# Stage-1 event order on the tensor engine: placing the degree check and the flag load, and moving the recount into the redo branch

A Trainium2 kernel in raw Bass, reviewed for correctness before it was run.

## The reference

~~~python
import numpy as np
import jax
import jax.numpy as jnp
def _softmax(x, axis=-1):
    return jax.nn.softmax(x, axis=axis)
def _gelu(x):
    return jax.nn.gelu(x, approximate=True)
def _silu(x):
    return jax.nn.silu(x)
def _sigmoid(x):
    return jax.nn.sigmoid(x)
def _layernorm(x, axis=-1, eps=1e-05):
    m = jnp.mean(x, axis=axis, keepdims=True)
    v = jnp.var(x, axis=axis, keepdims=True)
    return (x - m) / jnp.sqrt(v + eps)
def _scatter_add(tgt, idx, src, axis=0):
    return tgt.at[idx].add(src)
def _segment_sum(src, seg, n):
    return jax.ops.segment_sum(src, seg, n)
kernel_name = 'mk_gnn_preln_d1_gnn_r8_fece94'
def setup_inputs(seed: int=0):
    np.random.seed(seed)
    _w = jnp.asarray
    def _rec_inputs():
        import jax
        import jax.numpy as jnp
        _gk = jax.random.key(seed)
        x = -6.415e-05 + 1 * jax.random.normal(jax.random.fold_in(_gk, 1), (1250, 1024), jnp.float32)
        _s = jax.random.randint(jax.random.fold_in(_gk, 2), (20000,), 0, 1250, jnp.int32)
        _d = jax.random.randint(jax.random.fold_in(_gk, 3), (20000,), 0, 1250, jnp.int32)
        _loop = jnp.arange(1250, dtype=jnp.int32)
        src = jnp.concatenate([_s, _d, _loop])
        dst = jnp.concatenate([_d, _s, _loop])
        _o = jnp.argsort(dst, stable=True)
        src = src[_o]
        dst = dst[_o]
        return (x, src, dst)
    x, src, dst = _rec_inputs()
    def _L0_gnn_setup():
        import jax, jax.numpy as jnp
        import numpy as np
        N_NODES = 1250
        N_EDGES = 10000
        D = 1024
        def _sage_sum(h, src, dst, Ws, Wn, b):
            h_neigh = jax.ops.segment_sum(h[src], dst, num_segments=N_NODES)
            return h @ Ws + h_neigh @ Wn + b
        key = jax.random.key(seed)
        ks = jax.random.split(key, 8)
        s = 1.0 / np.sqrt(D)
        x = jax.random.normal(ks[0], (N_NODES, D), dtype=jnp.float32)
        edge_index = jax.random.randint(ks[1], (2, N_EDGES), 0, N_NODES, dtype=jnp.int32)
        Ws1 = jax.random.normal(ks[2], (D, D), dtype=jnp.float32) * s
        Wn1 = jax.random.normal(ks[3], (D, D), dtype=jnp.float32) * s
        b1 = jnp.zeros((D,), dtype=jnp.float32)
        Ws2 = jax.random.normal(ks[4], (D, D), dtype=jnp.float32) * s
        Wn2 = jax.random.normal(ks[5], (D, D), dtype=jnp.float32) * s
        b2 = jnp.zeros((D,), dtype=jnp.float32)
        return {'x': x, 'edge_index': edge_index, 'Ws1': Ws1, 'Wn1': Wn1, 'b1': b1, 'Ws2': Ws2, 'Wn2': Wn2, 'b2': b2}
    _L0_gnn_all = _L0_gnn_setup()
    _L0_gnn_in = {k: v for k, v in _L0_gnn_all.items() if k in ('Ws1', 'Wn1', 'b1', 'Ws2', 'Wn2', 'b2')}
    del _L0_gnn_all
    return {'x': x, 'src': src, 'dst': dst, 'L0_gnn_Ws1': _L0_gnn_in['Ws1'], 'L0_gnn_Wn1': _L0_gnn_in['Wn1'], 'L0_gnn_b1': _L0_gnn_in['b1'], 'L0_gnn_Ws2': _L0_gnn_in['Ws2'], 'L0_gnn_Wn2': _L0_gnn_in['Wn2'], 'L0_gnn_b2': _L0_gnn_in['b2']}
def reference(x, src, dst, L0_gnn_Ws1, L0_gnn_Wn1, L0_gnn_b1, L0_gnn_Ws2, L0_gnn_Wn2, L0_gnn_b2):
    import jax
    import jax.numpy as jnp
    def _L0_gnn_ref(x, edge_index, Ws1, Wn1, b1, Ws2, Wn2, b2):
        import jax, jax.numpy as jnp
        import numpy as np
        N_NODES = 1250
        N_EDGES = 10000
        D = 1024
        def _sage_sum(h, src, dst, Ws, Wn, b):
            h_neigh = jax.ops.segment_sum(h[src], dst, num_segments=N_NODES)
            return h @ Ws + h_neigh @ Wn + b
        src, dst = (edge_index[0], edge_index[1])
        h = _sage_sum(x, src, dst, Ws1, Wn1, b1)
        h = _sage_sum(h, src, dst, Ws2, Wn2, b2)
        return h
    edge_index = jnp.stack([src, dst])
    h = jnp.maximum(_layernorm(x, axis=-1), 0.0)
    x = x + _L0_gnn_ref(h, edge_index, L0_gnn_Ws1, L0_gnn_Wn1, L0_gnn_b1, L0_gnn_Ws2, L0_gnn_Wn2, L0_gnn_b2)
    return x
_drawn_inputs = setup_inputs
def setup_inputs(seed=0):
    import zlib
    import numpy as np
    out = dict(_drawn_inputs(seed))
    spreads = {'L0_gnn_b1': (0.0, 0.8), 'L0_gnn_b2': (0.0, 0.8)}
    factors = {}
    for name, (base, spread) in spreads.items():
        noise = np.random.default_rng([zlib.crc32(name.encode()), seed]).standard_normal(out[name].shape)
        drawn = base * np.exp(spread * noise) if base else spread * noise
        out[name] = jnp.asarray(drawn.astype(out[name].dtype))
    for name, factor in factors.items():
        out[name] = (out[name] * factor).astype(out[name].dtype)
    return out
~~~

## The kernel before

This version passed the check below.

Parts that the change does not touch are left out, as marked.

~~~python
import concourse.bass as bass
from concourse import mybir
from contextlib import ExitStack
F32 = mybir.dt.float32
F32R = mybir.dt.float32r
F16 = mybir.dt.float16
I32 = mybir.dt.int32
ALU = mybir.AluOpType
ACT = mybir.ActivationFunctionType
P = 128
N = 1250
D = 1024
E = 41250
KF = D // P
NT = -(-N // P)
LAST = N - (NT - 1) * P
NPAD = NT * P
HALF = D // 2
HI, LO = 0, 1
PRODUCTS = ((HI, HI), (HI, LO), (LO, HI))
CH = ((0, 416), (416, 416), (832, 418))
WIN = 16
NW = NPAD // WIN
WPT = P // WIN
ROW = 5
ROWX = 16
EROWS = E // ROW
SAMPLE = 3
EP = 125
EPP = E // EP
RPP = EPP // ROW
NSAMP = RPP // SAMPLE
KEY = WIN + 2
ANY = 8
NCOL = NT * WIN
GROUP = 3
NG = -(-NW // GROUP)
HOT = 4
NS = NW // 2
SPW = WPT // 2
SLAB_LAG = 6
EPS = 1e-5
EARLY = 8
LEAD, SPAN = 0, 80
LO_LAG = 8
HOT_AHEAD = 3
KB = KF // 2
MB = NT // 2
ROWS2 = MB * P
LEFT = {1: ((0, 0), (1, 1), ALU.add), 2: ((1, 0), (1, 1), ALU.add), 3: ((0, 0),), 4: ((1, 1),),
        5: ((0, 0), (0, 1), ALU.add), 6: ((1, 0), (0, 0), ALU.subtract), 7: ((0, 1), (1, 1), ALU.subtract)}
RIGHT = {1: ((0, 0), (1, 1), ALU.add), 2: ((0, 0),), 3: ((0, 1), (1, 1), ALU.subtract), 4: ((1, 0), (0, 0), ALU.subtract),
         5: ((1, 1),), 6: ((0, 0), (0, 1), ALU.add), 7: ((1, 0), (1, 1), ALU.add)}
TARGETS = {1: ((0, 0, ALU.add), (1, 1, ALU.add)), 2: ((1, 0, ALU.add), (1, 1, ALU.subtract)),
           3: ((0, 1, ALU.add), (1, 1, ALU.add)), 4: ((0, 0, ALU.add), (1, 0, ALU.add)),
           5: ((0, 0, ALU.subtract), (0, 1, ALU.add)), 6: ((1, 1, ALU.add),), 7: ((0, 0, ALU.add),)}
SEQUENCE = (("s", 3), ("s", 6), ("y", 7), ("s", 7), ("y", 4), ("s", 4), ("y", 1), ("s", 1), ("y", 5), ("s", 5),
            ("y", 2), ("s", 2), ("y", 3), ("y", 6))
STEPS = len(SEQUENCE) * KB
PARTIALS = len(SEQUENCE) * MB
BANKS2 = (6, 7, 0, 1, 2, 3, 4, 5)
PREP = 5
QUARTERS = ((0, 0), (1, 1), (0, 1), (1, 0))
SUMS = (1, 3, 6, 4, 7)
BATCHES = tuple((what, k) for what in ("s", "y") for k in range(KB))
NSUMS = len(BATCHES) * len(SUMS)
PARTS = 2 * (KF - 1) - 1
LOAD_AT = 2
def new_left(p):
    return p == 0 or SEQUENCE[p - 1][1] != SEQUENCE[p][1]
def left_number(p, k):
    return sum(new_left(q) for q in range(p)) * KB - (not new_left(p)) * KB + k
def left_is_sum(p):
    return len(LEFT[SEQUENCE[p][1]]) == 3
def right_is_sum(p):
    return len(RIGHT[SEQUENCE[p][1]]) == 3
def left_sums(p):
    return sum(KB for q in range(p + 1) if new_left(q) and left_is_sum(q))
def right_sums(n):
    return sum(right_is_sum(q // KB) for q in range(n))
def sum_of(n):
    what, m = SEQUENCE[n // KB]
    return BATCHES.index((what, n % KB)) * len(SUMS) + SUMS.index(m)
def prepared(part):
    return [i for i in range(NSUMS) if 1 + i * PARTS // NSUMS == part]
def evictions():
    seen = set()
    for p, (what, m) in enumerate(SEQUENCE):
        blocks = [(what, row, col) for row, col, _ in TARGETS[m]]
        for i in range(MB):
            for row, col, op in TARGETS[m]:
                yield p, i, row, col, op, "ACT" if what == "y" and (what, row, col) not in seen else "DVE"
        seen.update(blocks)
def evicted(engine, g):
    return sum(e[5] == engine and e[0] * MB + e[1] <= g for e in evictions())
def writes_of(what, row, col, i):
    seen, found = {"ACT": 0, "DVE": 0}, []
    for p, j, r, c, _, engine in evictions():
        seen[engine] += 1
        if (SEQUENCE[p][0], r, c, j) == (what, row, col, i):
            found.append((p, engine, seen[engine]))
    return found
def up(size):
    return -(-size // 32) * 32
def rows_of(t):
    return LAST if t == NT - 1 else P
def group_of(w):
    return w // GROUP
def last_of_group(w):
    return w % GROUP == GROUP - 1 or w == NW - 1
def slab_sequence():
    for i in (*range(EARLY, NT - 2), (NT - 2, NT - 1), (NT, NT + 1), *range(NT + 2, 2 * NT - 2)):
        tiles = i if isinstance(i, tuple) else (i,)
        yield from (("y1", tile, k) for k in range(KF) for tile in tiles)
    a, b = 2 * NT - 2, 2 * NT - 1
    yield from (("y1", i, k) for i in (a, b) for k in (5, 6))
    yield from (("y1", i, k) for i in (a, b) for k in (7, 0, 1, 2, 3, 4))
def first_slab(i):
    return 5 if i >= 2 * NT - 2 else 0
def last_slab(i):
    return 4 if i >= 2 * NT - 2 else KF - 1
def stage1_order():
    order, w = [], 0
    for n, slab in enumerate(slab_sequence()):
        order.append(slab)
        while w < NW and LEAD + (group_of(w) + 1) * GROUP * SPAN // NW <= n:
            order.append(("count", w))
            w += 1
    return order[:-12] + [("check",)] + order[-12:]
def y1_ends():
    events = stage1_order()
    return {max(p for p, e in enumerate(events) if e[:2] == ("y1", i)): i for i in range(EARLY, 2 * NT)}
def sync_order():
    ends = y1_ends()
    yield ("windows", EARLY - 1)
    for p, event in enumerate(stage1_order()):
        if event[:2] == ("y1", NT - 1):
            yield ("slab", event[2])
            if event[2] == 2:
                yield ("windows", EARLY)
        if event == ("y1", 2 * NT - 1, 6):
            yield ("w_st", 0)
        if p in ends and ends[p] == NT - 1:
            yield ("windows", EARLY + 1)
def scalar_order():
    ends = y1_ends()
    slabs = [p for p, event in enumerate(stage1_order()) if event[:2] == ("y1", NT - 1)]
    for p, event in enumerate(stage1_order()):
        if p in ends:
            yield ("y1", ends[p])
        if event[0] == "count" and last_of_group(event[1]):
            yield ("count", group_of(event[1]))
        if p - SLAB_LAG in slabs:
            yield ("slab", slabs.index(p - SLAB_LAG))
def vector_order():
    yield from (("hot", u) for u in range(HOT_AHEAD))
    slabs = [p for p, event in enumerate(stage1_order()) if event[:2] == ("y1", NT - 1)]
    for p, event in enumerate(stage1_order()):
        if event[0] == "count" and event[1] % 2 == 0 and event[1] // 2 + HOT_AHEAD < NS:
            yield ("hot", event[1] // 2 + HOT_AHEAD)
        if p - LO_LAG in slabs:
            yield ("slab", slabs.index(p - LO_LAG))
def gnn_kernel(nc, x, src, dst, ws1, wn1, b1, ws2, wn2, b2, out):
    edge_rows = nc.dram_tensor("edge_rows", (EROWS + P + 3, ROWX), F16, kind="Internal").ap()
    y1_dram = nc.dram_tensor("y1_dram", (N, D), F32, kind="Internal").ap()
    sums_dram = nc.dram_tensor("sums_dram", (NSUMS, P, 2, HALF), F32, kind="Internal").ap()
    ctx = ExitStack()
    with ctx:
        base = up(nc.sbuf_base)
        def at(name, shape, dt, offset):
            return nc.alloc_sbuf_tensor_at(name, shape, dt, offset=base + offset)
        def sem(name):
            return ctx.enter_context(nc.semaphore(name))
        AT0 = 2 * KF * NPAD * 4
        R0 = AT0 + NT * NPAD * 4
        W0 = R0 + 2 * HALF * 4 * NT
        HT = at("HT", [P, 2, KF, NPAD], F32R, 0)
        AT = at("AT", [P, NT, NPAD], F32R, AT0)
        xin = at("xin", [P, NT, D], F32, AT0)
        hbuf = at("hbuf", [P, 2, D], F32, AT0 + NT * D * 4)
        W = at("W", [P, KF, 2, HALF], F32R, W0)
        W_raw = at("W_raw", [P, KF, 2, HALF], F32, W0)
        o = R0
        hot_m = at("hot_m", [P, HOT, ROW, P, 2], F16, o); o += up(HOT * ROW * P * 2 * 2)
        hot_n = at("hot_n", [P, HOT, ROW, NCOL, 2], F16, o); o += up(HOT * ROW * NCOL * 2 * 2)
        HOT_END = o
        iota_m = at("iota_m", [P, P, 2], F16, o); o += up(P * 2 * 2)
        iota_n = at("iota_n", [P, NCOL, 2], F16, o); o += up(NCOL * 2 * 2)
        window_edges = at("window_edges", [P, NW, ROWX], F16, o); o += up(NW * ROWX * 2)
        pair_m = at("pair_m", [P, NS, ROW, 2], F16, o); o += up(NS * ROW * 2 * 2)
        pair_key = at("pair_key", [P, NS, ROW, 2], F16, o); o += up(NS * ROW * 2 * 2)
        win_start = at("win_start", [P, NW], F16, o); o += up(NW * 2)
        row_f = at("row_f", [1, NW], F32, o); o += up(NW * 4)
        row_i = at("row_i", [1, NW], I32, o); o += up(NW * 4)
        ident = at("ident", [P, P], F32, o); o += up(P * 4)
        edge_f16 = at("edge_f16", [EP, RPP, ROWX], F16, o); o += up(RPP * ROWX * 2)
        edge_ints = at("edge_ints", [EP, 2, EPP], I32, o); o += up(2 * EPP * 4)
        src_parts = at("src_parts", [EP, 2, EPP], I32, o); o += up(2 * EPP * 4)
        samples = at("samples", [EP, NSAMP, NW], F16, o); o += up(NSAMP * NW * 2)
        pad_row = at("pad_row", [P, ROWX], F16, o); o += up(ROWX * 2)
        assert o <= W0, o - W0
        any_cols = at("any_cols", [P, NT, P], F32, R0)
        o = R0 + NT * P * 4
        edges = at("edges", [EP, RPP, 3, ROW], F32, o); o += up(EPP * 3 * 4)
        any_m = at("any_m", [P, 2, P], F16, o); o += up(2 * P * 2)
        any_n = at("any_n", [P, 2, NT * P], F16, o); o += up(2 * NT * P * 2)
        any_iota = at("any_iota", [P, NT, P], F16, o); o += up(NT * P * 2)
        any_key = at("any_key", [EP, RPP, ROW], F32, o); o += up(EPP * 4)
        zeros = at("zeros", [P, P], F16, o); o += up(P * 2)
        assert o <= HOT_END, o - HOT_END
        o = W0 + KF * 2 * HALF * 4
        y1_out = at("y1_out", [P, 2, HALF], F32, o); o += up(2 * HALF * 4)
        C0 = o
        h1T = at("h1T", [P, KF, NPAD], F32, R0)
        ST0 = W0 + 5 * 2 * HALF * 4
        W_st = at("W_st", [P, 2, KF, P], F32R, ST0)
        W_st_raw = at("W_st_raw", [P, 2, KF, P], F32, ST0)
        y_st = at("y_st", [P, 2, NT, P], F32R, ST0 + 2 * D * 4)
        y_st_raw = at("y_st_raw", [P, 2, NT, P], F32, ST0 + 2 * D * 4)
        left = at("left", [P, KB, 2, ROWS2], F32R, W0)
        left_sum = at("left_sum", [P, KB, 2, ROWS2], F32, W0)
        prep = at("prep", [P, PREP, 2, HALF], F32R, W0)
        prep_sum = at("prep_sum", [P, PREP, 2, HALF], F32, W0)
        quarters = at("quarters", [P, len(QUARTERS), HALF], F32, ST0 + 2 * D * 4 + 2 * NPAD * 4)
# ... lines 225 to 236 left out
        degree = at("degree", [P, NG], F32, o); o += up(NG * 4)
        check = at("check", [P, 1], F32, o); o += 32
        ones = at("ones", [P, 1], F32, o); o += 32
        ones_f16 = at("ones_f16", [P, 1], F16, o); o += 32
# ... lines 241 to 243 left out
        flag_f = at("flag_f", [P, 1], F32, o); o += 32
        flag = at("flag", [1, 1], I32, o); o += 32
        assert base + o <= nc.sbuf_usable_end, (base + o, nc.sbuf_usable_end)
        PS = ctx.enter_context(nc.psum_tensor("PS", [P, 8, 512], F32))
        PSF = PS[:, :, :].rearrange("p b n -> p (b n)")
# ... lines 249 to 260 left out
        y1_done = sem("y1_done"); y1_freed = sem("y1_freed"); y1_saved = [sem(f"y1_saved_{i}") for i in range(2)]
        check_ready = sem("check_ready"); check_summed = sem("check_summed"); flag_ready = sem("flag_ready")
        g_self = sem("g_self"); g_ready = sem("g_ready"); g_free = sem("g_free"); g_counts = sem("g_counts"); g_saved = sem("g_saved"); g_written = sem("g_written")
        wst_in = sem("wst_in"); wst_hi = sem("wst_hi"); wst_lo = sem("wst_lo"); wst_used = sem("wst_used")
# ... lines 265 to 276 left out
        COUNT_BANKS = (4, 5)
        ACH = ((0, 4), (4, 4), (8, 2))
        CHBANK = ((0, 1, 2), (3, 4, 5))
        def h1_block(row, col, k):
            return h1T[:, col * KB + k, row * ROWS2:(row + 1) * ROWS2]
        def result(what, row, col, i):
            return (s2 if what == "s" else y2)[:, row * MB + i, col * HALF:(col + 1) * HALF]
        def wait_step(engine, n):
            p, k = divmod(n, KB)
            if k == KB - 1:
                engine.wait_ge(tile_done, (p + 1) * MB)
            else:
                engine.wait_ge(step_done, p * (KB - 1) + k + 1)
        block = ctx.enter_context(nc.Block())
        @block.sync
        def _(sp):
            def slab_used(k):
                if k == KF - 1:
                    sp.wait_ge(y1_done, NT)
                else:
                    sp.wait_ge(w_used, k + 1)
            def load_w(m, half, k):
# ... lines 299 to 312 left out
            for t in range(2, NT):
                load_x_tile(t)
            with nc.allow_non_contiguous_dma("4 KB bias as a column for each feature tile"):
                sp.dma_start(b1_sb[:, :], b1.rearrange("(k p) -> p k", p=P)).then_inc(consts_in, 16)
            sp.wait_ge(setup, 2)
# ... lines 318 to 321 left out
            def load_windows(a):
                _, rows = nc.values_load_multi_w_load_instructions(
                    row_i[0:1, a * WPT:(a + 1) * WPT], engines=(mybir.EngineType.SP,), min_val=0, max_val=EROWS,
                    skip_runtime_bounds_check_because="a count of sampled edges times 3, less 3 and at least 0: at most EROWS - 3")
                for j in range(WPT):
# ... lines 327 to 334 left out
            for what, n in sync_order():
                if what == "slab":
                    slab_used(n)
                    load_w(wn1, 1, n)
                elif what == "w_st":
                    sp.wait_ge(w_used, KF - 1 + 2)
                    load_w_st()
                else:
                    load_windows(n)
            sp.wait_ge(flag_ready, 1)
            redo = sp.value_load(flag[0:1, 0:1], min_val=0, max_val=1)
            with sp.If(redo != 0):
                sp.wait_ge(counts_saved, NG)
                for t in range(NT):
                    sp.wait_ge(g_saved, t + 1)
                    sp.dma_start(AT[:, :, t * P:(t + 1) * P].bitcast(F32), any_cols[:, :, :]).then_inc(g_written, 16)
            def quarter(what, row, col, k, to):
                return sp.dma_start(to, (ws2 if what == "s" else wn2)[row * HALF + k * P:row * HALF + (k + 1) * P,
                                                                      col * HALF:(col + 1) * HALF])
            def load_quarters(batch):
# ... lines 355 to 368 left out
            def load_right(n):
                if n >= KB:
                    wait_step(sp, n - KB)
                elif n == KB - 1:
                    sp.wait_ge(h1_done, KF)
                if right_is_sum(n // KB):
                    sp.dma_start(right[:, KB - 1 - n % KB, :, :].bitcast(F32), sums_dram[sum_of(n), :, :, :]).then_inc(right_in[n % KB], 16)
                else:
                    what, m = SEQUENCE[n // KB]
                    quarter(what, *RIGHT[m][0], n % KB, right_sum[:, KB - 1 - n % KB, LO, :]).then_inc(right_in[n % KB], 16)
# ... lines 379 to 404 left out
        def _(pool):
# ... lines 406 to 449 left out
            for a in range(NT):
# ... lines 451 to 453 left out
                def in_pairs(field):
                    return rows[:, :, field * ROW:(field + 1) * ROW].rearrange("p (u e) i -> p u e i", e=2)
                def pairs(tile):
                    return tile[:, a * SPW:(a + 1) * SPW, :, :].rearrange("p u i e -> p u e i")
                nc.gpsimd.tensor_copy(pairs(pair_m), in_pairs(0))
                nc.gpsimd.tensor_tensor(place, place, win_start[:, a * WPT:(a + 1) * WPT].unsqueeze(2).to_broadcast([P, WPT, ROW]),
# ... lines 460 to 492 left out
            for n in range(STEPS):
                (p, k), m = divmod(n, KB), SEQUENCE[n // KB][1]
                if new_left(p) and left_is_sum(p):
                    wait_step(pool, n - KB)
                    a, b, op = LEFT[m]
                    pool.wait_ge(h1_freed, 1 + 3 + 3 * (KB if a[1] == b[1] == 0 else KF))
                    nc.gpsimd.tensor_tensor(left_sum[:, k, LO, :], h1_block(*a, k), h1_block(*b, k), op).then_inc(left_summed, 1)
                if 3 * KB <= n < 3 * KB + NT:
                    add_bias(n - 3 * KB)
        @block.scalar
        def _(act):
# ... lines 504 to 552 left out
            def load_y_st(j):
                if j:
                    act.wait_ge(h1_done, j)
                else:
                    act.wait_ge(y1_saved[0], NT * 16)
                    act.wait_ge(y1_saved[1], NT * 16)
# ... lines 559 to 572 left out
            for what, n in scalar_order():
                if what == "slab":
                    w_high(KF + n, n)
                elif what == "count":
                    save_counts(n)
                else:
                    if n == 2 * NT - 1:
                        w_st_high(0)
                    save_y1(n)
            act.wait_ge(flag_ready, 1)
            redo = act.value_load(flag[0:1, 0:1], min_val=0, max_val=1)
            with act.If(redo != 0):
                for t in range(NT):
                    act.wait_ge(g_counts, t + 1)
# ... lines 587 to 622 left out
            def y2_split_high(half, t):
                r = rows_of(t)
                act.wait_ge(left_summed, left_sums(10 if half == 0 else len(SEQUENCE) - 1))
                act.wait_ge(dve_evicted, writes_of("y", t // MB, half, t % MB)[-1][2])
                nc.scalar.activation(y2_high[:r, 1 - half, t, :], y2[:r, t, half * HALF:(half + 1) * HALF],
# ... lines 628 to 631 left out
            for n in range(STEPS):
# ... lines 633 to 637 left out
                if new_left(p):
                    if left_is_sum(p):
                        act.wait_ge(left_summed, left_sums(p) - KB + k + 1)
                        whole = left_sum[:, k, LO, :]
                    else:
                        if n >= KB:
                            wait_step(act, n - KB)
                        act.wait_ge(h1_freed, 1 + 3 + 3 * (KF if n >= KB else KB))
                        whole = h1_block(*LEFT[m][0], k)
                    nc.scalar.activation(left[:, k, HI, :], whole, ACT.Copy).then_inc(left_hi, 1)
# ... lines 648 to 658 left out
        def _(dve):
# ... lines 660 to 685 left out
            def cast_edges():
# ... lines 687 to 690 left out
                def column(part):
                    return edge_f16[:, :, part * ROW:(part + 1) * ROW]
                nc.vector.tensor_copy(column(2), edge_ints[:, 1, :].rearrange("p (r c) -> p r c", c=ROW)).then_inc(edges_cast, 1)
                dve.wait_ge(src_split, 1)
# ... lines 695 to 735 left out
            for what, n in vector_order():
                if what == "hot":
                    one_hots(n)
                else:
                    if n == 0:
                        dve.wait_ge(w_lo, KF)
                    w_low(KF + n, n)
            dve.wait_ge(counts_saved, NG)
            nc.vector.reduce_sum(check[:, 0:1], degree[:, :], axis=mybir.AxisListType.X).then_inc(check_ready, 1)
            dve.wait_ge(check_summed, 1)
            chain(nc.vector.tensor_scalar(flag_f[0:1, 0:1], PS[0:1, 0, 0:1], float(E), None, ALU.not_equal))
            nc.vector.tensor_copy(flag[0:1, 0:1], flag_f[0:1, 0:1]).then_inc(flag_ready, 1)
            dve.wait_ge(flag_ready, 1)
            redo = dve.value_load(flag[0:1, 0:1], min_val=0, max_val=1)
            with dve.If(redo != 0):
                nc.vector.tensor_copy(edges[:, :, :, :].rearrange("p r a c -> p r (a c)"), edge_f16[:, :, 0:3 * ROW])
                for c in range(NT):
# ... lines 753 to 755 left out
                for t in range(NT):
# ... lines 757 to 764 left out
                    dve.wait_ge(g_self, NT + 3 * t + 3)
                    with dve.Fori(0, RPP // 2) as pair:
                        for q in range(2 * ROW):
                            odd, i = divmod(q, ROW)
# ... lines 769 to 788 left out
            def evict(p, tiles):
                what = SEQUENCE[p][0]
                for q, i, row, col, op, engine in evictions():
                    if q == p and i in tiles and engine == "DVE":
                        g, t = p * MB + i, row * MB + i
                        r = rows_of(t) if what == "s" else P
                        earlier = [w for w in writes_of(what, row, col, i) if w[0] < p]
                        if earlier:
                            dve.wait_ge(dve_evicted if earlier[-1][1] == "DVE" else act_evicted, earlier[-1][2])
                        else:
                            dve.wait_ge(x2_biased[col], t + 1)
                        dve.wait_ge(tile_done, g + 1)
# ... lines 801 to 805 left out
                r, c = rows_of(t), slice(half * HALF, (half + 1) * HALF)
                dve.wait_ge(y2_hi, half * NT + t + 1)
                nc.vector.tensor_tensor(y2_low[:r, t, c], y2[:r, t, c], y2_high[:r, 1 - half, t, :].bitcast(F32),
                                        ALU.subtract).then_inc(y2_lo, 1)
            for n in range(STEPS):
                (p, k), m = divmod(n, KB), SEQUENCE[n // KB][1]
                if n == KB:
                    for t in range(NT):
                        add_bias(t)
                if k == 2 and n >= KB:
                    evict(p - 1, range(2))
                if new_left(p):
                    dve.wait_ge(left_hi, left_number(p, k) + 1)
                    whole = left_sum[:, k, LO, :] if left_is_sum(p) else h1_block(*LEFT[m][0], k)
                    nc.vector.tensor_tensor(left[:, k, LO, :], whole, left[:, k, HI, :].bitcast(F32),
                                            ALU.subtract).then_inc(left_lo, 1)
                if not right_is_sum(p):
                    dve.wait_ge(right_hi, n - right_sums(n) + 1)
                    nc.vector.tensor_tensor(right[:, KB - 1 - k, LO, :], right_sum[:, KB - 1 - k, LO, :],
                                            right[:, KB - 1 - k, HI, :].bitcast(F32), ALU.subtract).then_inc(right_lo, 1)
                if k == 2 and n >= KB:
                    evict(p - 1, range(2, MB))
                if 11 * KB <= n < 11 * KB + NT:
                    y2_split_low(0, n - 11 * KB)
            evict(len(SEQUENCE) - 1, range(MB))
            for t in range(NT):
                y2_split_low(1, t)
            for half in range(2):
                for t in range(NT):
                    g, r = PARTIALS + half * NT + t, rows_of(t)
                    c = s2[:r, t, half * HALF:(half + 1) * HALF]
                    dve.wait_ge(dve_evicted, done[0])
                    dve.wait_ge(tile_done, g + 1)
                    nc.vector.tensor_tensor(c, c, PS[:r, BANKS2[g % 8], :], ALU.add).then_inc(out_ready, 1)
        @block.tensor
        def _(pe):
            def count_window(w):
                g, col, (u, e) = group_of(w), w % GROUP * NCOL, divmod(w, 2)
                pe.wait_ge(hot_ready, u + 1)
                if w % GROUP == 0 and g >= 2:
                    pe.wait_ge(counts_saved, g - 1)
                for i in range(ROW):
                    ins = nc.tensor.matmul(PS[:, COUNT_BANKS[g % 2], col:col + NCOL], hot_m[:, u % HOT, i, :, e],
                                           hot_n[:, u % HOT, i, :, e], start=i == 0, stop=i == ROW - 1)
                ins.then_inc(hot_free, 1)
            def slab_products(bank, t, k, first, last):
                r = rows_of(t)
                for m, (a, b) in enumerate(PRODUCTS):
                    ins = nc.tensor.matmul(PS[:r, bank, :], HT[:, a, k, t * P:t * P + r], W[:, k, b, :],
                                           start=first and m == 0, stop=last and m == 2)
                return ins
            def y1_products(i, k, first, last):
                (half, t), bank = divmod(i, NT), BR1 + i % Y1_BANKS
                if first:
                    pe.wait_ge(y1_freed, i + 1)
                    pe.wait_ge(ht_lo, t + 1)
                if t == 0:
                    pe.wait_ge(w_lo, half * KF + k + 1)
                ins = slab_products(bank, t, k, first, last)
                if last:
                    ins.then_inc(y1_done, 1)
                elif t == NT - 1:
                    ins.then_inc(w_used, 1)
            pe.wait_ge(setup, 6)
            def transposes(t):
                r = rows_of(t)
                pe.wait_ge(h_ready, t + 1)
                if t >= 2:
                    pe.wait_ge(ht_lo, t - 1)
                for k in range(KF):
                    c = 2 * (t % 2) * 512 + k * P
                    last = nc.tensor.transpose(PSF[:, c:c + r], hbuf[:r, t % 2, k * P:(k + 1) * P], ident[:r, :r])
                last.then_inc(h_turned, 1)
            transposes(0)
            for i in range(EARLY):
                for k in range(KF):
                    y1_products(i, k, k == 0, k == KF - 1)
                    if i == 0 and k == 1:
                        transposes(1)
                    if k == 3:
                        transposes(i + 2)
                    if i == 1 and k == 1:
                        pe.wait_ge(sampled, 1)
                        for q in range(NSAMP):
                            ins = nc.tensor.matmul(PS[0:1, 5, 0:NW], ones_f16[:EP, :], samples[:, q, :],
                                                   start=q == 0, stop=q == NSAMP - 1)
                        ins.then_inc(counted, 1)
            pe.wait_ge(ht_lo, NT)
            for what, *rest in stage1_order():
                n, step = (rest + [None])[0], rest[1:]
                if what == "y1":
                    i, k = n, step[0]
                    y1_products(i, k, k == first_slab(i), k == last_slab(i))
                elif what == "count":
                    count_window(n)
                else:
                    pe.wait_ge(check_ready, 1)
                    nc.tensor.matmul(PS[0:1, 0, 0:1], ones[:, :], check[:, :], start=True, stop=True).then_inc(check_summed, 1)
            pe.wait_ge(flag_ready, 1)
            redo = pe.value_load(flag[0:1, 0:1], min_val=0, max_val=1)
            with pe.If(redo != 0):
                for t in range(NT):
                    if t:
                        pe.wait_ge(g_saved, t)
                    pe.wait_ge(g_ready, t * EPP + 1)
                    for bank, (c, n) in enumerate(ACH):
                        nc.tensor.matmul(PS[:, bank, 0:n * P], zeros[:EP, :], any_n[:EP, 0, c * P:(c + n) * P], start=True, stop=False)
                    with pe.Fori(0, RPP // 2) as pair:
                        for q in range(2 * ROW):
                            pe.wait_ge(g_ready, pair * (2 * ROW) + (t * EPP + q + 1))
                            for bank, (c, n) in enumerate(ACH):
                                ins = nc.tensor.matmul(PS[:, bank, 0:n * P], any_m[:EP, q % 2, :],
                                                       any_n[:EP, q % 2, c * P:(c + n) * P], start=False, stop=False)
                            ins.then_inc(g_free, 1)
                    for bank, (c, n) in enumerate(ACH):
                        ins = nc.tensor.matmul(PS[:, bank, 0:n * P], zeros[:EP, :], any_iota[:EP, c:c + n, :],
                                               start=False, stop=True)
                    ins.then_inc(g_counts, 1)
                pe.wait_ge(g_written, 16 * NT)
            def feature_tile(j, parity, dt):
                banks = CHBANK[parity]
                pe.wait_ge(h1_freed, j * 3 + 1)
                pe.wait_ge(wst_lo, j + 1)
                for k in range(KF):
                    for m, (a, b) in enumerate(PRODUCTS):
                        for c, (o_, w_) in enumerate(CH):
                            ins = nc.tensor.matmul(PS[:, banks[c], 0:w_], W_st[:, a, k, :], HT[:, b, k, o_:o_ + w_],
                                                   start=k == 0 and m == 0, stop=False)
                ins.then_inc(wst_used, 1)
                pe.wait_ge(yst_lo, j * 2 + 2)
                for s in range(NT):
                    r = rows_of(s)
                    for part in (HI, LO):
                        for c, (o_, w_) in enumerate(CH):
                            ins = nc.tensor.matmul(PS[:, banks[c], 0:w_], y_st[:r, part, s, :].bitcast(dt),
                                                   AT[:r, s, o_:o_ + w_].bitcast(dt),
                                                   start=False, stop=s == NT - 1 and part == LO)
                ins.then_inc(h1_done, 1)
            def bank_free(g):
                if g < 8:
                    if g >= 2:
                        pe.wait_ge(h1_freed, 1 + 3 + 3 * (KF if BANKS2[g] > 2 else KF - 1))
                elif g - 8 < PARTIALS:
                    pe.wait_ge(act_evicted, evicted("ACT", g - 8))
                    pe.wait_ge(dve_evicted, evicted("DVE", g - 8))
                else:
                    pe.wait_ge(out_ready, g - 8 - PARTIALS + 1)
            def partial_products(p):
                for k in range(KB):
                    pe.wait_ge(left_lo, left_number(p, k) + 1)
                    if right_is_sum(p):
                        pe.wait_ge(right_in[k], 16 * (p + 1))
                    else:
                        pe.wait_ge(right_lo, p * KB + k - right_sums(p * KB) + 1)
                    for i in range(MB):
                        g = p * MB + i
                        if k == 0:
                            bank_free(g)
                        for j, (a, b) in enumerate(PRODUCTS):
                            ins = nc.tensor.matmul(PS[:, BANKS2[g % 8], :], left[:, k, a, i * P:(i + 1) * P], right[:, KB - 1 - k, b, :],
                                                   start=k == 0 and j == 0, stop=k == KB - 1 and j == 2)
                        if k == KB - 1:
                            ins.then_inc(tile_done, 1)
                    if k < KB - 1:
                        ins.then_inc(step_done, 1)
            def neighbours(half, t, dt):
                g = PARTIALS + half * NT + t
                bank_free(g)
                for s in range(NT):
                    r = rows_of(s)
                    if t == 0:
                        pe.wait_ge(y2_lo, half * NT + s + 1)
                    for part in (HI, LO):
                        y = y2_high[:r, 1 - half, s, :] if part == HI else y2_low[:r, s, half * HALF:(half + 1) * HALF]
                        ins = nc.tensor.matmul(PS[:rows_of(t), BANKS2[g % 8], :],
                                               AT[:r, s, t * P:t * P + rows_of(t)].bitcast(dt), y.bitcast(dt),
                                               start=s == 0 and part == HI, stop=s == NT - 1 and part == LO)
                ins.then_inc(tile_done, 1)
            for want, dt in ((0, F32R), (1, F32)):
                with pe.If(redo == want):
                    for j in range(KF):
                        feature_tile(j, j % 2, dt)
                    for p in range(len(SEQUENCE)):
                        partial_products(p)
                    for half in range(2):
                        for t in range(NT):
                            neighbours(half, t, dt)
def kernel(x, src, dst, L0_gnn_Ws1, L0_gnn_Wn1, L0_gnn_b1, L0_gnn_Ws2, L0_gnn_Wn2, L0_gnn_b2):
    import numpy as np
    import concourse.bacc as bacc
    from concourse.bass_utils import run_bass_kernel_spmd
    nc = bacc.Bacc("TRN2", target_bir_lowering=False, num_devices=1, dynamic_dma_scratch_size=1024)
    arrays, args = {}, []
    for name, a in (("x", x), ("src", src), ("dst", dst), ("ws1", L0_gnn_Ws1), ("wn1", L0_gnn_Wn1), ("b1", L0_gnn_b1),
                    ("ws2", L0_gnn_Ws2), ("wn2", L0_gnn_Wn2), ("b2", L0_gnn_b2)):
        a = np.ascontiguousarray(a)
        arrays[name + "_in"] = a
        args.append(nc.dram_tensor(name + "_in", a.shape, mybir.dt.from_np(a.dtype), kind="ExternalInput").ap())
    args.append(nc.dram_tensor("out_0", (N, D), F32, kind="ExternalOutput").ap())
    gnn_kernel(nc, *args)
    r = run_bass_kernel_spmd(nc, [arrays], core_ids=[0])
    return r.results[0]["out_0"]
~~~

## The change

The change hides the latency of the degree check behind the last slab products of stage 1. The check matmul is issued earlier in the stage-1 order. A new "flag" event lets the tensor engine wait for the flag and load `redo` while eight slab products are still to be issued. The separate `If(redo != 0)` becomes a function `recount()` called at the head of the `redo == 1` branch, so the common path takes one branch fewer.

~~~diff
--- before.py
+++ after.py
@@ -125,9 +125,9 @@
         order.append(slab)
         while w < NW and LEAD + (group_of(w) + 1) * GROUP * SPAN // NW <= n:
             order.append(("count", w))
             w += 1
-    return order[:-12] + [("check",)] + order[-12:]
+    return order[:-20] + [("check",)] + order[-20:-8] + [("flag",)] + order[-8:]
 def y1_ends():
     events = stage1_order()
     return {max(p for p, e in enumerate(events) if e[:2] == ("y1", i)): i for i in range(EARLY, 2 * NT)}
 def sync_order():
@@ -897,14 +897,15 @@
                     i, k = n, step[0]
                     y1_products(i, k, k == first_slab(i), k == last_slab(i))
                 elif what == "count":
                     count_window(n)
-                else:
+                elif what == "check":
                     pe.wait_ge(check_ready, 1)
                     nc.tensor.matmul(PS[0:1, 0, 0:1], ones[:, :], check[:, :], start=True, stop=True).then_inc(check_summed, 1)
-            pe.wait_ge(flag_ready, 1)
-            redo = pe.value_load(flag[0:1, 0:1], min_val=0, max_val=1)
-            with pe.If(redo != 0):
+                else:
+                    pe.wait_ge(flag_ready, 1)
+                    redo = pe.value_load(flag[0:1, 0:1], min_val=0, max_val=1)
+            def recount():
                 for t in range(NT):
                     if t:
                         pe.wait_ge(g_saved, t)
                     pe.wait_ge(g_ready, t * EPP + 1)
@@ -982,8 +983,10 @@
                                                start=s == 0 and part == HI, stop=s == NT - 1 and part == LO)
                 ins.then_inc(tile_done, 1)
             for want, dt in ((0, F32R), (1, F32)):
                 with pe.If(redo == want):
+                    if want:
+                        recount()
                     for j in range(KF):
                         feature_tile(j, j % 2, dt)
                     for p in range(len(SEQUENCE)):
                         partial_products(p)
~~~

## The check

The check is the build for the chip, then a run in the instruction-level simulator with its race detector on. The run must end, and the outputs must be finite and agree with the reference within bounds. The ways it can end:

A. it passes
B. a data race: two accesses to the same memory (SBUF, PSUM or DRAM) that nothing orders, a PSUM bank conflict among them
C. a semaphore race: a wait that different increments can meet, or an increment or clear that is not ordered with a wait and can change what the wait sees
D. deadlock or hang: instructions wait on each other for ever, whether the build finds the cycle, the simulator stops, or the run times out
E. NaN or inf turns up in an output or on the way
F. wrong values: finite, but they differ from the reference by more than the check allows
G. a read of memory that was never written or still holds another tile's data, or an access out of bounds
H. the build refuses the kernel: no space, an operand or instruction that the hardware rules do not allow, or a check of the builder such as low-precision accumulation
I. the chip stops the program with an error

## The review, before the run

**Place of the check in the order (highest risk).** The check event makes PE run `pe.wait_ge(check_ready, 1)`. DVE raises `check_ready` only after `dve.wait_ge(counts_saved, NG)`. The check must therefore stand after the last count window in PE's program order.

Numbers:
- NT = 10, KF = 8, NPAD = 1280, NW = 80, GROUP = 3 and NG = 27.
- `slab_sequence` yields 16 slabs for tiles (8, 9), 16 for (10, 11), 48 for tiles 12 to 17, and 4 + 12 for tiles 18 and 19. That is 96 slabs, n = 0 to 95.
- The condition `LEAD + (group_of(w) + 1) * GROUP * SPAN // NW <= n` reduces to 3(g + 1) <= n.
- Group 25 (windows 75 to 77) follows slab 78. Group 26 (windows 78 and 79) follows slab 81.
- The order has 96 + 80 = 176 events.

The tail, read backwards, is slabs 95 to 82 (14 events), count 79, count 78, slabs 81, 80 and 79, then count 77. That makes exactly 20 events. Counted forwards, `order[:-20]` holds 156 events: slabs 0 to 78 (79) and counts 0 to 76 (77).

So `("check",)` now stands immediately before count 77, with windows 77, 78 and 79 still to be issued. The old `order[:-12]` put it after slab 83, behind every count.

**What each engine does there.**
- PE stops at `check_ready >= 1` with `hot_free` raised for windows 0 to 76, which is 77 increments.
- ACT reaches `save_counts(25)`, which `scalar_order` yields at the event of window 77. The body is not shown, but it copies a group's finished counts, so it must wait for that group's last window.
- `counts_saved` rises once per group, as `pe.wait_ge(counts_saved, g - 1)` in `count_window` shows. It stands at 25 at most.
- DVE has no work that would release PE. Its last one-hot, unit 39, is issued at the event of window 72, and its slot needs only unit 35 (windows 70 and 71). DVE then waits for `counts_saved >= 27`.

PE waits for DVE, DVE waits for ACT, and ACT waits for PE's window 77. Nothing else increments `check_ready` or `counts_saved`. The cycle does not depend on data or timing.

**The new flag event, taken alone.** It stands eight events from the end. DVE needs only `check_summed` from PE to produce `flag_ready`, and no later slab. ACT, SP and DVE read the same flag, and nothing decrements the semaphore. This wait would be safe if the check were placed correctly.

**PSUM bank 0.** The check writes `PS[0:1, 0, 0:1]`. Bank 0 last held transposes, and `pe.wait_ge(ht_lo, NT)` precedes the loop. DVE reads the sum before raising `flag_ready`, and PE waits for that before `feature_tile(0)` or `recount()` writes bank 0. This is safe.

**Recount inside the branch.** `redo` is 0 or 1, so `redo != 0` and `redo == 1` select the same runs. `recount()` still runs before `feature_tile`, and its final `pe.wait_ge(g_written, 16 * NT)` is kept. Its semaphore arithmetic is unchanged.

**Other users of `stage1_order`.** `y1_ends`, `sync_order`, `scalar_order` and `vector_order` compare event contents or positions derived from the same list. A one-element `("flag",)` matches none of their tests. The slabs of tile 9, which drive the lagged positions, come early and do not move. PE's unpacking `(rest + [None])[0]` accepts the new event.

**Shapes, dtypes and numerics.** No operand changes. Everything before event 156 is issued as in the version that passed, so a race or a bad read has no new place to appear first.

Least trusted place: `order[:-20] + [("check",)]`.

Chances: A 2%, B 1%, C 1%, D 94%, E 0%, F 1%, G 0%, H 1%, I 0%.

Forecast: D

## The result

The version deadlocked.

~~~text
DeadlockException: Deadlock detected!
simulate(): machine quiescent with 30 timeline(s) still parked — deadlock:
  core 0 I-1215: parked on SemWait { wait: SyncWait { sync_type: semaphore, id: 159, ant_name: Some("y1_done"), wait_mode: sem_ge_imm, wait_value: Some(20), wait_reg: None }, receive_overhead_ns: 8 }
  core 0 I-1772: parked on DeviceAcquire { device: Engine { engine: Activation, component: WAIT_STAGE }, role: OTHER, parts: DeviceParts { mask: 65535, mode: 0 } }
  core 0 I-1772: parked on SemWait { wait: SyncWait { sync_type: semaphore, id: 157, ant_name: Some("hot_free"), wait_mode: sem_ge_imm, wait_value: Some(86), wait_reg: None }, receive_overhead_ns: 8 }
  core 0 I-1774: parked on DeviceAcquire { device: Engine { engine: Activation, component: WAIT_STAGE }, role: OTHER, parts: DeviceParts { mask: 65535, mode: 0 } }
  core 0 I-2555: parked on SemWait { wait: SyncWait { sync_type: semaphore, id: 158, ant_name: Some("counts_saved"), wait_mode: sem_ge_imm, wait_value: Some(27), wait_reg: None }, receive_overhead_ns: 7 }
  core 0 I-2557: parked on DeviceAcquire { device: Engine { engine: DVE, component: WAIT_STAGE }, role: OTHER, parts: DeviceParts { mask: 65535, mode: 0 } }
  core 0 I-2559: parked on DeviceAcquire { device: Engine { engine: DVE, component: WAIT_STAGE }, role: OTHER, parts: DeviceParts { mask: 65535, mode: 0 } }
  core 0 I-2562: parked on DeviceAcquire { device: Engine { engine: DVE, component: WAIT_STAGE }, role: OTHER, parts: DeviceParts { mask: 65535, mode: 0 } }
  core 0 I-6253: parked on DeviceAcquire { device: Engine { engine: PE, component: WAIT_STAGE }, role: OTHER, parts: DeviceParts { mask: 65535, mode: 0 } }
  core 0 I-6253: parked on SemWait { wait: SyncWait { sync_type: semaphore, id: 163, ant_name: Some("check_ready"), wait_mode: sem_ge_imm, wait_value: Some(1), wait_reg: None }, receive_overhead_ns: 29 }
  core 0 I-6255: parked on DeviceAcquire { device: Engine { engine: PE, component: WAIT_STAGE }, role: OTHER, parts: DeviceParts { mask: 65535, mode: 0 } }
  core 0 I-6256: parked on DeviceAcquire { device: Engine { engine: PE, component: WAIT_STAGE }, role: OTHER, parts: DeviceParts { mask: 65535, mode: 0 } }
  core 0 I-6257: parked on DeviceAcquire { device: Engine { engine: PE, component: WAIT_STAGE }, role: OTHER, parts: DeviceParts { mask: 65535, mode: 0 } }
  core 0 I-6258: parked on DeviceAcquire { device: Engine { engine: PE, component: WAIT_STAGE }, role: OTHER, parts: DeviceParts { mask: 65535, mode: 0 } }
[cut]
~~~

## The repair

A later version passed the same check. Against the failing version:

~~~diff
--- before.py
+++ after.py
@@ -120,19 +120,19 @@
 def last_slab(i):
     return 4 if i >= 2 * NT - 2 else KF - 1
 def stage1_order():
     order, w = [], 0
     for n, slab in enumerate(slab_sequence()):
         order.append(slab)
         while w < NW and LEAD + (group_of(w) + 1) * GROUP * SPAN // NW <= n:
             order.append(("count", w))
             w += 1
-    return order[:-20] + [("check",)] + order[-20:-8] + [("flag",)] + order[-8:]
+    return order[:-12] + [("check",)] + order[-12:-5] + [("flag",)] + order[-5:]
 def y1_ends():
     events = stage1_order()
     return {max(p for p, e in enumerate(events) if e[:2] == ("y1", i)): i for i in range(EARLY, 2 * NT)}
 def sync_order():
     ends = y1_ends()
     yield ("windows", EARLY - 1)
     for p, event in enumerate(stage1_order()):
         if event[:2] == ("y1", NT - 1):
             yield ("slab", event[2])
~~~

## Why

**The fault.** The line at fault is `return order[:-20] + [("check",)] + order[-20:-8] + [("flag",)] + order[-8:]` in `stage1_order`. It places the check by counting events from the end, but those events mix slab products with count windows.

With NT = 10, KF = 8, NW = 80 and GROUP = 3, `slab_sequence` gives 96 slabs, numbered 0 to 95. The insertion test becomes 3(g + 1) <= n. Windows 75, 76 and 77 (group 25) therefore follow slab 78, and windows 78 and 79 (group 26) follow slab 81. The end of the list, before the check is inserted, is:

- slab 78, count 75, count 76, count 77
- slabs 79, 80 and 81, count 78, count 79
- slabs 82 to 95

From count 77 to the end there are 1 + 3 + 2 + 14 = 20 events. `order[:-20]` thus stops after count 76, and the check comes before windows 77, 78 and 79.

**The cycle, with each waiter and holder in code order:**

- On PE, `pe.wait_ge(check_ready, 1)` stands before `count_window(77)`, whose last matmul carries `ins.then_inc(hot_free, 1)`. I-6253, on PE, is parked on `check_ready` 1.
- On DVE, `dve.wait_ge(counts_saved, NG)`, with NG = 27, stands before the `reduce_sum` that carries `then_inc(check_ready, 1)`. I-2555 is parked on `counts_saved` 27.
- On ACT, `save_counts(25)` follows the event of window 77 in `scalar_order`, and the saves of groups 25 and 26 are still owed. I-1772, on Activation, is parked on `hot_free` 86.

PE waits for DVE, DVE waits for ACT, and ACT waits for a matmul that PE has not reached.

The number 86 fits group 25. Its last window is the 78th, and 78 + 8 = 86. The extra 8 equals 2 * HOT, which suggests eight increments made in the omitted lines. Some extra must exist, because `count_window` alone gives only 80 and the earlier version passed. With windows 0 to 76 done the count would be 85, one short.

The wait of I-1215 on `y1_done` 20 is a consequence. PE stops after slab 78, and tile 17 ends only at slab 79, so 17 tiles at most are done.

**The repair.** `order[:-12] + [("check",)]` returns the check to its place in the version that passed: after slab 83 and behind count 79. All windows are then issued before PE waits, ACT can save group 26, and `counts_saved` can reach 27. This cures the order and does not merely silence the check.

The repair also moves the flag from eight events before the end to five. That has no part in curing this cycle: PE was parked at the check and never reached the flag. The producer of `flag_ready` needs `check_summed` from PE, and the code shown gives it no need of a later slab. The new flag event, `recount()` and the merged branch all remain in the version that passed, so they were not the cause.

**Not settled.** Changing only -20 to -12 and leaving the flag at -8 was not run. By the count above, a cut of 14 would also stand behind count 79; that was not run either. The bodies of `save_counts` and `one_hots` are omitted. The lines for I-1215 and I-2555 name no engine; the second is matched to DVE by its value and its place in the code.

## On a chip

A chip would hang as well, because the waits form a cycle that depends on neither data nor timing. This rests on the code, on the waits that the tool printed, and on the Trainium skill's page "Debugging Trainium Hangs", which names an unsatisfiable set of semaphore waits as a cause of kernel hangs.

## The review in hindsight

The review was right, and the deciding step was listing the tail event by event: "That makes exactly 20 events." This showed that `order[:-20]` cuts between count 76 and count 77. It then followed `check_ready` back through `counts_saved` to window 77 and found the same three waits that the tool printed on PE, Activation and `counts_saved`.

It also judged the new flag event safe "if the check were placed correctly". The repaired version keeps that event, three events later, and passes.

One detail is incomplete. The review puts `hot_free` at "77 increments", which counts only those made in `count_window`. The printed wait of 86 shows that more are made elsewhere, in omitted lines. The conclusion does not depend on the absolute value, since ACT is one window short either way.

## What to carry to other kernels

When a blocking event is placed in an engine's program by a slice counted from the end, write out the last events by kind and see which ones fall behind it. Every increment that the wait's producer needs from the waiting engine, through all engines between, must be issued before the wait. Here moving a wait eight events earlier to hide latency carried it past three count windows, and the wait depended on all of them.
